# A change to a kernel

A Trainium2 kernel in raw Bass. Each change is traced through the code before it is run; then its result is given, and at the end why.

## The inputs

From the reference program:

~~~python
kernel_name = 'mk_conv_seq_d2_conv_nchw256_r2_c8f706'
~~~

The reference program's inputs, by name, type and shape:

~~~text
x: float32 [4, 128, 32, 32]
L0_conv_tm1_w: float32 [4, 128, 3, 3]
L0_conv_tm1_b: float32 [4]
L0_conv_tr1_w: float32 [2, 128, 3, 3]
L0_conv_tr1_b: float32 [2]
L0_conv_dcn1_w: float32 [128, 128, 3, 3]
L0_conv_bn1_g: float32 [128]
L0_conv_bn1_b: float32 [128]
L0_conv_tm2_w: float32 [4, 128, 3, 3]
L0_conv_tm2_b: float32 [4]
L0_conv_tr2_w: float32 [2, 128, 3, 3]
L0_conv_tr2_b: float32 [2]
L0_conv_dcn2_w: float32 [128, 128, 3, 3]
L0_conv_bn2_g: float32 [128]
L0_conv_bn2_b: float32 [128]
L1_conv_wq: float32 [16, 128]
L1_conv_bq: float32 [16]
L1_conv_wk: float32 [16, 128]
L1_conv_bk: float32 [16]
L1_conv_wv: float32 [128, 128]
L1_conv_bv: float32 [128]
L1_conv_gamma: float32 []
~~~

## The kernel

This version passes the check below. Parts that the changes do not touch are left out, as marked.

~~~python
import concourse.bass as bass
from concourse import mybir
from contextlib import ExitStack
def deform_resblock_attention(nc, x, tm_w, tm_b, tr_w, tr_b, dcn_w, bn_g, bn_b,
                              wq, bq, wk, bk, wv, bv, gamma, out, tables):
    f32, i32, bf16 = mybir.dt.float32, mybir.dt.int32, mybir.dt.bfloat16
    ALU, ACT, AX = mybir.AluOpType, mybir.ActivationFunctionType, mybir.AxisListType
    N, C, H, W = x.shape
    HW = H * W
    PIX = N * HW
    P = 128
    assert N * W == P and C == P
# ... lines 13 to 15 left out
    BANK = 512
    TS = HW // P
    TROWS = P // W
    GTILES = BANK // P
    IGROUPS = TS // GTILES
    GROUPS = N * IGROUPS
    GT = TAPS * GTILES
    ITILES = IGROUPS * GT
    TILES = GROUPS * GT
    DENSE_FROM = TAPS // 2
    DENSE = [2] * GROUPS
    MOST = max(DENSE)
    GATHER = [[k for k in range(TAPS) if not DENSE_FROM <= k < DENSE_FROM + d] for d in DENSE]
    STEPS = [len(taps) for taps in GATHER]
    FIRST = [sum(STEPS[:g]) for g in range(GROUPS + 1)]
    BLOCKS = [(g, s) for g in range(GROUPS) for s in range(STEPS[g])]
    NB = len(BLOCKS)
# ... lines 33 to 39 stand in the diff
    ST_RING = 6
    SEL_RING = 3
    PARTS = 3
    HK = PARTS * W
    ROUND = 12582912.0
    REACH = P - W
    BN_EPS = 1e-5
    D = wq.shape[0]
    LAYERS = 2
    BV = LAYERS * NOFF
    GAM = BV + C
    ROWLEN = GAM + 1
    Q_PARTS = "hhmmhl"
    K_PARTS = "hmhmlh"
    STACK = len(Q_PARTS) * D
    KROWS = STACK + 3
    PART_AT = {part: i * 2 * D for i, part in enumerate("hml")}
    COPIES = len(PART_AT)
    assert COPIES * 2 * D == STACK
    with ExitStack() as ctx:
        def sb(name, shape, dt=f32):
            return ctx.enter_context(nc.sbuf_tensor(name, shape, dt))
        def sem(name):
            return ctx.enter_context(nc.semaphore(name))
        X = sb("X", [P, PIX])
        A = [sb(f"A{l}", [P, PIX]) for l in range(LAYERS)]
# ... lines 66 to 93 left out
        HS = sb("HS", [HK, 2, MOST, 2, BANK], bf16)
        SEL = sb("SEL", [P, QT + 1, P], bf16)
        ST = sb("ST", [P, ST_RING, BANK])
        CTD = sb("CTD", [P, BANK])
        V = sb("V", [P, V_RING, GTILES, C])
        U = sb("U", [P, V_RING, GTILES, C])
        CT = sb("CT", [P, 2, BANK])
# ... lines 101 to 105 left out
        stats = sb("stats", [P, GROUPS, 6])
# ... lines 107 to 118 left out
        qk_T = sb("qk_T", [P, STACK])
        pick = sb("pick", [STACK, 2, STACK], bf16)
        wv_T = sb("wv_T", [P, C])
        cols_row = sb("cols_row", [1, 3, STACK])
        cols = sb("cols", [STACK, 3])
        nmax = sb("nmax", [P, N, TS])
        nmax_r = sb("nmax_r", [P, 2, TS])
        nmax_p = sb("nmax_p", [P, 2, 3, TS], bf16)
        einv = sb("einv", [P, N, TS])
        stacks = sb("stacks", [P, N, 2, HW], bf16)
        yT = ST[:, 0:2, :].rearrange("p r (t c) -> p (r t) c", c=C)
        dcn_nat = [A[1][:, l * C * TAPS:(l + 1) * C * TAPS] for l in range(LAYERS)]
        stack_words = stacks[:].rearrange("p n b k -> p (n b k)").bitcast(f32)
        off_nat = [A[1][0:NOFF, LAYERS * C * TAPS:(LAYERS + 1) * C * TAPS], stack_words[0:NOFF, 0:C * TAPS]]
        stack_tail = stack_words[:, C * TAPS:]
        HX = stack_tail[:, 0:2 * BANK].rearrange("p (r k) -> p r k", r=2)
        HATS = MOST * GTILES * 2 * W
        hatf, hatr = [stack_tail[:, 2 * BANK + j * HATS:2 * BANK + (j + 1) * HATS]
                      .rearrange("p (t a w) -> p t a w", a=2, w=W) for j in range(2)]
        F = A[1]
        probs = A[0][:].rearrange("p (r k) -> p r k", r=4)
        PRING = 4
        qk32 = XT[0:STACK, 0:TS, :].rearrange("p t k -> p (t k)")
        resid = XT[0:STACK, TS:2 * TS, :].rearrange("p t k -> p (t k)")
        pieces = XT[0:STACK, 2 * TS:2 * TS + TS // 2, :].rearrange("p t k -> p (t k)").bitcast(bf16)
        gflat = G[:].rearrange("p a b c -> p (a b c)")
        vT = gflat[:, 0:N * TS * (C + 1)].rearrange("p (n t c) -> p n t c", n=N, t=TS)
        parts = gflat[0:STACK, 5 * HW:5 * HW + HW // 2].bitcast(bf16)
        OUT = gflat[:, 6 * HW:7 * HW].rearrange("p (b k) -> p b k", b=2)
        seli = gflat[:, 0:(QT + 1) * P].bitcast(i32).rearrange("p (q j) -> p q j", j=P)
        bank = [ctx.enter_context(nc.psum_tensor(f"bank{i}", [P, BANK], f32))[:] for i in range(2)]
        pair = [ctx.enter_context(nc.psum_tensor(f"pair{i}", [P, 2 * BANK], f32)) for i in range(3)]
        bank += [pair[2][:, 0:BANK], pair[2][:, BANK:2 * BANK]]
        out_acc = bank[0:3]
# ... lines 153 to 156 left out
        conv_acc = pair[0][:, 0:BANK]
        dense_acc = pair[0][:, BANK:2 * BANK]
        hat_acc = pair[1][:, 0:BANK]
        job_acc = pair[1][:, BANK:2 * BANK]
# ... lines 161 to 203 left out
        misc_free = sem("misc_free")
        first_v = sem("first_v")
# ... lines 206 to 210 left out
        stack_first = sem("stack_first")
        pick_ready = sem("pick_ready")
        keymax_full = sem("keymax_full")
        keymax_free = sem("keymax_free")
        score_full = sem("score_full")
        max_split = sem("max_split")
        stack_full = sem("stack_full")
        expd = sem("expd")
        weighed = sem("weighed")
# ... lines 220 to 246 left out
        AHEAD = 2
        TURN_AT = {n: 2 + 2 * (n - AHEAD) for n in range(AHEAD, N)}
        SUMS_AT = {n: TURN_AT[N - 1] + 2 + 3 * (n - AHEAD) for n in range(AHEAD, N)}
        TURN_FIRST = {at: n for n, at in TURN_AT.items()}
        TURN_SECOND = {at + 1: n for n, at in TURN_AT.items()}
        PRODUCTS = {at: n for n, at in SUMS_AT.items()}
        SUM_X = {at + 1: n for n, at in SUMS_AT.items()}
        SUM_Y = {at + 2: n for n, at in SUMS_AT.items()}
        RELU = {at - 2: n for n, at in TURN_AT.items()}
        POSITIONS = max(SUM_Y) + 1
        WEIGHTS = {6: 1, POSITIONS + 1: 2, POSITIONS + 3: 3}
# ... lines 258 to 264 stand in the diff
            for at, count in enumerate(ROWS[g]):
                done = sum(ROWS[g][:at])
                USED[FIRST[g] - (g > 0) + at] = [(g, y) for y in range(done, done + count)]
        TAP_DONE = {i: (g, y // QT) for i, rows in USED.items() for g, y in rows if y % QT == QT - 1}
        def hat_op(i):
            g, s = BLOCKS[i]
            if g + 1 == GROUPS:
                return None
            return ({2: ("turn", 0), 3: ("spread", 0), 4: ("turn", 1), 6: ("spread", 1)} if g == 0 else
                    {0: ("turn", 0), 2: ("spread", 0), 4: ("turn", 1), 6: ("spread", 1)}).get(s)
        def hats_step(i):
            if i < 2:
                return 1, {0: "split", 1: "last"}[i]
            g, s = BLOCKS[i]
            if g + 2 >= GROUPS:
                return None, None
            return g + 2, {2: "first", 4: "split", 6: "last"}.get(s)
        def casts_step(i):
            if i < 2:
                return 1, {0: "top", 1: "middle"}[i]
            g, s = BLOCKS[i]
            if g + 2 >= GROUPS:
# ... lines 287 to 293 stand in the diff
            return (hat_acc if n < AHEAD else job_acc)[:, 0:TS * TAPS * NOFF]
        def setup_acc(i):
            return pair[0][:, BANK:2 * BANK] if i < 4 else job_acc
        def block_tile(i):
            g, s = BLOCKS[i]
# ... lines 299 to 316 stand in the diff
        def slot_max(n, step):
            return SLOT_MAX[n].get(step, ())
        def misc_jobs(n, step):
            return [job for job in MISC[n].get(step, ()) if job[1] < N]
        LAST_JOBS = [("y", N - 1, half) for half in range(2)]
# ... lines 322 to 360 stand in the diff
            def load_image(n):
                sp.dma_start(X[:, n * HW:(n + 1) * HW], x[n].rearrange("c h w -> c (h w)")).then_inc(x_in[n], 16)
            def load_dcn(m):
                sp.dma_start(dcn_nat[m][:], dcn_w[m].rearrange("o c i j -> o (c i j)")).then_inc(dcnw_in[m], 16)
            def write_table(l, n):
                sp.wait_ge(xt_dve, l * N + n + 1)
                sp.wait_ge(xt_act, l * N + n + 1)
                for s, (dy, dx) in enumerate(CORNERS):
                    first = TABLE_AT[n] + W + 1 - (dy * W + dx)
                    sp.dma_start(tables[min(n, 1)][first:first + HW, s * C:(s + 1) * C].rearrange("(t p) c -> p t c", p=P),
                                 XT[:, n * TS:(n + 1) * TS, :]).then_inc(table_out[l][n], 16)
# ... lines 372 to 404 left out
            for n in range(N):
                for half in range(2):
                    sp.wait_ge(out_ready, n * 2 + half + 1)
                    sp.dma_start(out[n].rearrange("c h w -> c (h w)")[:, half * BANK:(half + 1) * BANK],
# ... lines 409 to 412 left out
        def _(pool):
# ... lines 414 to 432 left out
            for j, held in enumerate((Q_PARTS, K_PARTS)):
                for b, part in enumerate(held):
                    at = PART_AT[part] + j * D
                    last = pool.tensor_copy(pick[:, j, b * D:(b + 1) * D], identb[0:STACK, at:at + D])
            last.then_inc(pick_ready, 1)
            for l in range(LAYERS):
                pool.wait_ge(fill_out, 16 * FILLS)
                for i, (g, s) in enumerate(BLOCKS):
# ... lines 441 to 446 left out
                    for r in range(GTILES):
# ... lines 448 to 450 left out
                        at = block_tile(i) + r
                        pool.indirect_dma_start(
                            G[:, i % UNITS, r, :], None, tables[min(n, 1)][:, :],
                            bass.IndirectOffsetOnAxis(rowi[:, at:at + 1], 0)) \
                            .then_inc(gathered[i % UNITS][r], 16)
            pool.wait_ge(turned_cp[1], NB)
            pool.memset(stacks[STACK:KROWS, :, 0, :], 1.0).then_inc(ones_ready, 1)
            pool.wait_ge(ones_ready, 1)
            pool.memset(vT[:, :, :, C:C + 1], 1.0).then_inc(ones_ready, 1)
            pool.wait_ge(ones_ready, 2)
        @block.scalar
        def _(act):
# ... lines 463 to 468 left out
            for l in range(LAYERS):
                def relu_input(n):
                    if l:
                        own = slice(n * HW, (n + 1) * HW)
                        act.activation(XN[1][:, own], A[0][:, own], ACT.Relu, bias=bn_shift,
                                       scale=bn_scale).then_inc(xn_ready, 1)
                def z_copy(n):
                    act.wait_ge(z_pe, l * N + n + 1)
                    act.copy(ZS[:].rearrange("p x t j -> p t x j"),
                             z_acc(n).rearrange("p (t x j) -> p t x j", t=TS, x=KH)).then_inc(z_act, 1)
                def u_copy(n):
                    act.wait_ge(u_pe, l * N + n + 1)
                    act.copy(US[:].rearrange("p t y j -> p (t y j)"), u_acc).then_inc(u_act, 1)
                def xt_copy(n):
# ... lines 483 to 485 left out
                    act.copy(XT[:, n * TS + 4:(n + 1) * TS, :], turn_acc(n, 1)[:]).then_inc(xt_act, 1)
                def setup(i):
                    act.wait_ge(setup_pe, i + 1)
                    if i == 0:
                        act.copy(off_T[0][:], setup_acc(i)[:, 0:TAPS * NOFF])
                        act.copy(rowb[:, 0:NOFF], setup_acc(i)[:, 128:128 + NOFF])
                    elif i < 7:
                        m, third = divmod(i - 1, 3)
                        k0, k1 = (0, 4, 8, 9)[third:third + 2]
                        act.copy(dcn_T[m][:, k0:k1, :].rearrange("p k o -> p (k o)"), setup_acc(i)[:, 0:(k1 - k0) * P])
                    else:
                        act.copy(off_T[1][:], setup_acc(i)[:, 0:TAPS * NOFF])
                        act.copy(rowb[:, NOFF:ROWLEN], setup_acc(i)[:, 128:128 + ROWLEN - NOFF])
                        act.copy(wv_T[:], setup_acc(i)[:, 384:512])
                        act.copy(cols[:], setup_acc(i)[0:STACK, 60:63])
                        for j in range(2):
                            at = 320 + j * 32
                            act.copy(qk_T[:].rearrange("p (c j d) -> p c j d", j=2, d=D)[:, :, j, :],
                                     setup_acc(i)[:, at:at + D].unsqueeze(1).broadcast_to([P, COPIES, D]))
                    act.drain().then_inc(setup_cp, 1)
                if l:
                    act.wait_ge(norm_ready, 1)
                    act.wait_ge(acc_cp[0], GROUPS)
# ... lines 509 to 535 left out
                def hats_top(g):
# ... lines 537 to 540 left out
                    act.copy(HP[:, g % 2, 0:tiles, :, 0, :].rearrange("p t a w -> p (t a) w"),
                             hatf[:, 0:tiles].rearrange("p t a w -> p (t a) w")).then_inc(hats_high[l], 1)
                def hats_middle(g):
                    act.wait_ge(hats_rest[l], g + 1)
                    tiles = DENSE[g] * GTILES
                    act.copy(HP[:, g % 2, 0:tiles, :, 1, :].rearrange("p t a w -> p (t a) w"),
                             hatr[:, 0:tiles].rearrange("p t a w -> p (t a) w")).then_inc(hats_mid[l], 1)
                def hats_copy(g, j):
                    act.wait_ge(hats_turned[l], TAP0[g] + j + 1)
                    act.copy(HS[:, g % 2, j, :, :].rearrange("q a p -> q (a p)"),
                             hat_acc.bitcast(bf16)[0:HK, :]).then_inc(hs_ready[l], 1)
                def column_copy(g, j):
# ... lines 553 to 556 left out
                    act.copy(HX[:, d % 2, :], hat_acc).then_inc(hx_ready[l], 1)
                def dense_copy(g, j):
# ... lines 559 to 562 left out
                    act.copy(CTD[:], dense_acc).then_inc(dense_cp[l], 1)
                def group_copy(g):
                    act.wait_ge(conv_mm[l], FIRST[g + 1])
                    act.copy(A[l][:, g * BANK:(g + 1) * BANK], conv_acc).then_inc(acc_cp[l], 1)
# ... lines 567 to 576 left out
                for i, (g, s) in enumerate(BLOCKS):
# ... lines 578 to 580 left out
                    act.copy(CT[:, i % 2, :], turn_bank).then_inc(turned_cp[l], 1)
                    if i + 3 < NB:
                        if BLOCKS[i + 3][1] == 0 and BLOCKS[i + 3][0] % IGROUPS == 0:
                            act.wait_ge(wgt_ready, l * N + BLOCKS[i + 3][0] // IGROUPS + 1)
                        scale(i + 3, range(0, GTILES // 2))
                    if i and hat_op(i - 1):
                        what, j = hat_op(i - 1)
                        (hats_copy if what == "turn" else column_copy)(BLOCKS[i - 1][0] + 1, j)
# ... lines 589 to 594 left out
                    made, what = casts_step(i)
                    if what == "top":
                        hats_top(made)
                    if what == "middle":
# ... lines 599 to 609 left out
                group_copy(GROUPS - 1)
                act.wait_ge(var_ready, l + 1)
                act.sqrt(root, veps).then_inc(root_ready, 1)
            act.activation(warm[:], ones[:, 0:1], ACT.Exp)
            act.wait_ge(norm_ready, 2)
            def relu(n):
                for half in range(2):
                    own = slice(n * HW + half * BANK, n * HW + (half + 1) * BANK)
                    act.wait_ge(res_add, 2 * n + half + 1)
                    act.activation(F[:, own], F[:, own], ACT.Relu, bias=bn_shift).then_inc(f_ready, 1)
            def cols_of(half):
                return slice(half * BANK, (half + 1) * BANK) if half is not None else slice(0, HW)
            def misc_copy(job):
                what, n, half = job
                if what == "p":
# ... lines 625 to 627 left out
                    act.activation(qk32[:, cols_of(half)], job_bank(job)[0:STACK], ACT.Identity,
                                   bias=cols[:, 0:1]).then_inc(qk_cp, 1)
                    if n:
                        act.wait_ge(qk_cp, 2 * n + half + 1)
                        act.sem_inc(misc_free, 1)
                if what in "qk" and (n or what == "q"):
                    act.wait_ge(misc_full, JOB[job] + 1)
                    act.copy(stacks[0:STACK, n, "qk".index(what), cols_of(half)],
                             job_bank(job)[0:STACK]).then_inc(stack_ready, 1)
                    if n:
                        act.wait_ge(stack_ready, 2 + 4 * (n - 1) + 2 * "qk".index(what) + half + 1)
                        act.sem_inc(misc_free, 1)
            def high(n, half=None):
                act.wait_ge(qk_cp, 2 * n + (half if half is not None else 1) + 1)
                if n:
                    act.wait_ge(pieces_ready, piece_no(n - 1, 1) + 1)
                act.copy(parts[:, cols_of(half)], qk32[:, cols_of(half)]).then_inc(part_cast, 1)
# ... lines 645 to 654 stand in the diff
                    act.wait_ge(misc_full, JOB["y", n - 1, 1] + 1)
                for t in range(YD, TS):
# ... lines 657 to 672 stand in the diff
                high(0, half)
            for half in range(2):
                middle(0, half)
            for half in range(2):
                misc_copy(("q", 0, half))
            relu(1)
# ... lines 679 to 699 stand in the diff
                    for job in misc_jobs(n, step):
                        misc_copy(job)
                    if n + 1 < N and step == SPLIT + 1:
                        rows_copy(n + 1)
                    high_at, middle_at = (4, 5) if n == 0 else (1, 3)
                    if n + 2 < N and step == high_at:
                        high(n + 2)
                    if n + 2 < N and step == middle_at:
                        middle(n + 2)
                    if n + 1 < N and step == TS - 1:
                        exps(n + 1, 0)
# ... lines 711 to 714 left out
        def _(dve):
            steps = [0]
            def step(instruction):
                steps[0] += 1
                instruction.then_inc(dve_step, 1)
                dve.wait_ge(dve_step, steps[0])
# ... lines 721 to 734 left out
            def tile_range(n0, n1):
                return slice(n0 * ITILES, n1 * ITILES)
            def positions(n0, n1):
                tiles = tile_range(n0, n1)
                off = OFT[:, n0:n1, :, :].rearrange("p n t j -> p j (n t)")
                cur = slice(n0 * TS, n1 * TS)
# ... lines 741 to 743 left out
                dve.tensor_tensor(rowpos[:, :, 0, cur], base[:, :, cur], off[:, 0:4:2], ALU.subtract)
                dve.tensor_copy(rowpos[:, :, 1, cur], base[:, :, cur])
                step(dve.tensor_tensor(rowpos[:, :, 2, cur], base[:, :, cur], off[:, 0:4:2], ALU.add))
                for a in range(2):
# ... lines 748 to 751 left out
                    dve.tensor_tensor(dst[:, 0], src, cross, ALU.subtract)
# ... lines 753 to 755 left out
            def sample_rows(n0, n1):
# ... lines 757 to 762 left out
                for n in range(n0, n1):
                    own = tile_range(n, n + 1)
                    last = dve.tensor_scalar(rowi[:, own], rowf[:, own], float(TABLE_AT[n] + W + 1), None, ALU.add)
                last.then_inc(rows_ready, 1)
            def bilinear_weights(n):
                tiles = tile_range(n, n + 1)
                step(dve.tensor_tensor(dist[:, 0], pos[:, :, tiles], low[:, :, tiles], ALU.subtract))
# ... lines 770 to 779 left out
            for l in range(LAYERS):
# ... lines 781 to 803 left out
                positions(1, AHEAD)
                sample_rows(1, AHEAD)
                dve.wait_ge(wgt_ready, l * N + 1)
                def corner_sums(i):
                    for r in range(GTILES):
                        tile = block_tile(i) + r
                        dve.wait_ge(gathered[i % UNITS][r], gathers(l, i))
                        dve.wait_ge(scaled[l], GTILES * i + r + 1)
                        for corner_no, to in ((1, V), (2, U)):
                            last = dve.scalar_tensor_tensor(
                                to[:, i % V_RING, r, :], G[:, i % UNITS, r, corner_no * C:(corner_no + 1) * C],
# ... lines 815 to 821 stand in the diff
                def hats_first(g):
                    tiles = DENSE[g] * GTILES
                    at = g * GT + DENSE_FROM * GTILES
                    hat2 = hatf[:, 0:tiles].rearrange("p t a w -> p (t a) w")
                    step(dve.tensor_tensor(
                        hatf[:, 0:tiles],
                        pos[:, :, at:at + tiles].rearrange("p a t -> p t a").unsqueeze(3)
                        .broadcast_to([P, tiles, 2, W]),
                        grid_w[:].unsqueeze(1).unsqueeze(1).broadcast_to([P, tiles, 2, W]), ALU.subtract))
                    step(dve.scalar_tensor_tensor(hat2, hat2, -1.0, hat2, ALU.mult, ALU.max))
                    dve.tensor_scalar(hat2, hat2, 1.0, -1.0, ALU.min, ALU.add).then_inc(hats_full[l], 1)
                def hats_split(g):
# ... lines 834 to 836 left out
                    dve.tensor_tensor(hatr[:, 0:tiles].rearrange("p t a w -> p (t a) w"),
                                      hatf[:, 0:tiles].rearrange("p t a w -> p (t a) w"),
                                      HP[:, g % 2, 0:tiles, :, 0, :].rearrange("p t a w -> p (t a) w"),
                                      ALU.subtract).then_inc(hats_rest[l], 1)
                def hats_last(g):
# ... lines 842 to 844 left out
                    dve.tensor_tensor(HP[:, g % 2, 0:tiles, :, 2, :].rearrange("p t a w -> p (t a) w"),
                                      hatr[:, 0:tiles].rearrange("p t a w -> p (t a) w"),
                                      HP[:, g % 2, 0:tiles, :, 1, :].rearrange("p t a w -> p (t a) w"),
                                      ALU.subtract).then_inc(hats_ready[l], 1)
# ... lines 849 to 857 left out
                def group_stats(g):
                    dve.wait_ge(acc_cp[l], g + 1)
                    dve.bn_stats(stats[:, g, :], A[l][:, g * BANK:(g + 1) * BANK]).then_inc(acc_stats[l], 1)
# ... lines 861 to 869 left out
                for i, (g, s) in enumerate(BLOCKS):
# ... lines 871 to 873 left out
                    if more:
                        if BLOCKS[i + 2][1] == 0 and BLOCKS[i + 2][0] % IGROUPS == 0:
                            dve.wait_ge(wgt_ready, l * N + BLOCKS[i + 2][0] // IGROUPS + 1)
# ... lines 877 to 881 left out
                    made, what = hats_step(i)
                    if what == "first":
                        hats_first(made)
                    if what == "split":
                        hats_split(made)
                    if what == "last":
# ... lines 888 to 898 left out
                group_stats(GROUPS - 1)
                dve.wait_ge(acc_stats[l], GROUPS)
# ... lines 901 to 912 left out
                dve.tensor_tensor(bn_shift, bn[l][:, 1:2], mscale, ALU.subtract).then_inc(norm_ready, 1)
            dve.wait_ge(norm_ready, LAYERS)
            dve.wait_ge(acc_cp[1], GROUPS)
            def add_residual(n):
                for half in range(2):
                    own = slice(n * HW + half * BANK, n * HW + (half + 1) * BANK)
                    dve.scalar_tensor_tensor(F[:, own], F[:, own], bn_scale, X[:, own], ALU.mult,
                                             ALU.add).then_inc(res_add, 1)
            def cols_of(half):
                return slice(half * BANK, (half + 1) * BANK) if half is not None else slice(0, HW)
            def take_high(n, half=None):
                at = cols_of(half)
                dve.wait_ge(part_cast, cast_no(n, half or 0) + 1)
                dve.scalar_tensor_tensor(resid[:, at], parts[:, at], cols[:, 1:2], qk32[:, at],
                                         ALU.mult, ALU.add).then_inc(resid_ready, 1)
            def take_middle(n, half=None):
                at = cols_of(half)
                dve.wait_ge(part_cast, cast_no(n, 2 + half if half is not None else 1) + 1)
                if n:
                    dve.wait_ge(misc_full, JOB["k", n - 1, 1] + 1)
                dve.scalar_tensor_tensor(pieces[:, at], parts[:, at], cols[:, 2:3], resid[:, at],
                                         ALU.mult, ALU.add).then_inc(pieces_ready, 1)
            def first_stack(half):
                dve.wait_ge(misc_full, JOB["k", 0, half] + 1)
                dve.tensor_copy(stacks[0:STACK, 0, 1, cols_of(half)],
                                job_bank(("k", 0, half))[0:STACK]).then_inc(stack_first, 1)
            def key_max(n, t):
# ... lines 940 to 956 stand in the diff
                    tiles = min(3, TS - t)
                    sums = out_acc[t // 3][:, 0:tiles * (C + 1)].rearrange("p (t c) -> p t c", c=C + 1)[:, :, C]
                    dve.reciprocal(einv[:, n, t:t + tiles], sums).then_inc(einv_ready, 1)
                dve.wait_ge(einv_ready, 3 * (n + 1))
                for t in range(YD):
                    dve.tensor_scalar(yT[:, t, :], out_tile(t)[:, 0:C], einv[:, n, t:t + 1], None,
                                      ALU.mult).then_inc(y_ready, 1)
            def misc_copy(job):
                what, n, half = job
                if what == "v":
                    dve.wait_ge(misc_full, JOB[job] + 1)
                    dve.tensor_tensor(vT[:, n, 4 * half:4 * half + 4, 0:C],
                                      job_bank(job).rearrange("p (t c) -> p t c", c=C),
                                      rowb[:, BV:BV + C].unsqueeze(1).broadcast_to([P, 4, C]),
                                      ALU.add).then_inc(misc_free if n else first_v, 1)
                if what == "y":
# ... lines 973 to 975 left out
                    dve.scalar_tensor_tensor(OUT[:, half, :], job_bank(job), rowb[:, GAM:GAM + 1],
                                             F[:, n * HW + half * BANK:n * HW + (half + 1) * BANK],
                                             ALU.mult, ALU.add).then_inc(out_ready, 1)
                    dve.wait_ge(out_ready, 2 * n + half + 1)
                    dve.sem_inc(misc_free, 1)
            add_residual(0)
            add_residual(1)
            for half in range(2):
                take_high(0, half)
            for half in range(2):
# ... lines 986 to 1010 stand in the diff
                        split_max(n + 1)
                    for job in misc_jobs(n, at):
                        misc_copy(job)
                    high_at, middle_at = (4, 5) if n == 0 else (2, 4)
                    if n + 2 < N and at == high_at:
                        take_high(n + 2)
                    if n + 2 < N and at == middle_at:
                        take_middle(n + 2)
                    if n + 3 < N and at == 4:
                        add_residual(n + 3)
            normalise(N - 1)
            for job in LAST_JOBS:
                misc_copy(job)
        @block.tensor
        def _(pe):
# ... lines 1026 to 1035 left out
            for l in range(LAYERS):
                def turn_input(n, half):
                    if n >= AHEAD:
                        if half:
                            pe.wait_ge(xt_dve, l * N + n + 1)
                        elif n > AHEAD:
                            pe.wait_ge(xt_act, l * N + n)
                    elif l * N + n:
# ... lines 1044 to 1052 left out
                def products(n, half):
                    if half == 0:
# ... lines 1055 to 1059 left out
                        elif n > AHEAD:
                            pe.wait_ge(off_ready, l * N + n)
                        elif l and n == 0:
# ... lines 1063 to 1085 left out
                def setup(i):
# ... lines 1087 to 1101 left out
                    elif i < SETUPS - 1:
                        m, third = divmod(i - 1, 3)
# ... lines 1104 to 1106 left out
                    else:
                        pe.wait_ge(small_in, 16 * SMALL)
                        pe.wait_ge(consts_dve, 2 + MASKS)
                        for j in range(3):
                            pe.matmul(setup_acc(i)[0:STACK, 60 + j:61 + j], cols_row[:, j, :], ones[:, 0:1],
# ... lines 1112 to 1133 left out
                    turn_input(0, 1)
                    products(0, 0)
                    products(0, 1)
                    sum_x(0)
                    sum_y(0)
                for n in range(1, AHEAD):
                    image_in(n)
                    turn_input(n, 0)
                    turn_input(n, 1)
                    products(n, 0)
                    products(n, 1)
# ... lines 1145 to 1151 stand in the diff
                        pe.wait_ge(corner[l], GTILES * (i + 1))
                    if i:
                        pe.wait_ge(turned_cp[l], i)
                    for r in range(GTILES):
                        to = turn_bank[:, r * P:(r + 1) * P]
                        last = pe.matmul(to, V[:, i % V_RING, r, :], ident, start=True, stop=by_dve, is_transpose=True)
                        if not by_dve:
                            last = pe.matmul(to, U[:, i % V_RING, r, :], ident, start=False, stop=True,
                                             is_transpose=True)
                    last.then_inc(turned[l], 1)
                def turn_hats(g, j):
# ... lines 1163 to 1179 left out
                def spread_rows(g, y):
                    j, t = divmod(y, QT)
# ... lines 1182 to 1187 left out
                def use_dense(g, y):
                    j, t = divmod(y, QT)
# ... lines 1190 to 1203 left out
                def conv(i):
                    g, s = BLOCKS[i]
# ... lines 1206 to 1208 left out
                    pe.matmul(conv_acc, dcn_T[l][:, GATHER[g][s], :], CT[:, i % 2, :], start=(s == 0),
                              stop=(s == STEPS[g] - 1)).then_inc(conv_mm[l], 1)
# ... lines 1211 to 1226 left out
                for i, (g, s) in enumerate(BLOCKS):
# ... lines 1228 to 1249 left out
                    if hat_op(i):
                        what, j = hat_op(i)
                        (turn_hats if what == "turn" else spread_columns)(g + 1, j)
# ... lines 1253 to 1257 left out
            pe.wait_ge(acc_cp[1], GROUPS)
            pe.wait_ge(identb_ready, 1)
            def misc_job(job):
                what, n, half = job
                to = job_bank(job)
                if misc_uses(job) > 0:
                    pe.wait_ge(misc_free, misc_uses(job))
                if what == "p":
                    if n == 1:
                        if half == 0:
                            pe.wait_ge(stack_ready, 2)
                        else:
                            pe.wait_ge(stack_first, 2)
                    pe.wait_ge(f_ready, 2 * n + half + 1)
                    last = pe.matmul(to[0:STACK], qk_T[:], F[:, n * HW + half * BANK:n * HW + (half + 1) * BANK],
                                     start=True, stop=True)
                elif what in "qk":
                    pe.wait_ge(pieces_ready, piece_no(n, half) + 1)
                    last = pe.matmul(to[0:STACK], pick[:, "qk".index(what), :],
                                     pieces[:, half * BANK:(half + 1) * BANK], start=True, stop=True)
                elif what == "v":
                    for j in range(4):
                        at = n * HW + (4 * half + j) * P
                        last = pe.matmul(to[:, j * P:(j + 1) * P], F[:, at:at + P], wv_T[:], start=True, stop=True)
                else:
                    pe.wait_ge(y_ready, n * YD + min(4 * half + 4, YD))
                    if half:
                        pe.wait_ge(y_act, (n + 1) * (TS - YD))
                    last = transposes(to, [yT[:, 4 * half + j, :] for j in range(4)])
                last.then_inc(misc_full, 1)
            def key_scores(n, t):
                if t == 0:
                    pe.wait_ge(stack_ready, 2 + 4 * n)
# ... lines 1291 to 1353 stand in the diff
            warm_up(3, misc[:])
            pe.wait_ge(pick_ready, 1)
            for job in FIRST_JOBS[4:]:
                misc_job(job)
            key_scores(0, 0)
            key_scores(0, 1)
# ... lines 1360 to 1397 stand in the diff
                        key_scores(n + 1, t)
                    for job in jobs:
                        misc_job(job)
            for job in LAST_JOBS:
                misc_job(job)
_LAYER = ['tm{}_w', 'tm{}_b', 'tr{}_w', 'tr{}_b', 'dcn{}_w', 'bn{}_g', 'bn{}_b']
_ATTN = ['wq', 'bq', 'wk', 'bk', 'wv', 'bv', 'gamma']
def kernel(**inputs):
    import numpy as _np
    import concourse.bacc as _bacc
    from concourse import mybir as _mybir
# ... lines 1409 to 1427 left out
~~~

## The check

Each version is built for the chip and then run in the instruction-level simulator with its race detector on. The run must end, and the outputs must be finite and agree with the reference within bounds. A version can fail by a data race, a semaphore race, a deadlock, NaN or inf, wrong values, a read of memory that it has not written, or a refusal by the build. The simulator fills memory that was never written with NaN and refuses most reads of bytes that still belong to an earlier tile.

## Change 1, to the kernel above

~~~diff
--- before.py
+++ after.py
@@ -33,7 +33,7 @@
     TAP0 = [sum(DENSE[:g]) for g in range(GROUPS + 1)]
     NT = TAP0[GROUPS]
     QT = TS
-    ADD_STEPS = (1, 3, 5)
+    ADD_STEPS = [(1, 3, 5)] * (GROUPS - 1) + [tuple(range(STEPS[GROUPS - 1]))]
     CORNERS = [(0, 0), (0, 1), (1, 0), (1, 1)]
     UNITS = 4
     V_RING = 4
@@ -258,7 +258,7 @@
         LATE_SETUP = {POSITIONS + 1 + i: 4 + i for i in range(4)}
         SETUPS = 8
         assert POSITIONS < FIRST[3] and max(WEIGHTS) + 3 < FIRST[4]
-        ROWS = [[2, 3, 3, 3, 3, 2] if g == 0 else [2, 2, 2, 2, 3, 3, 2] for g in range(GROUPS)]
+        ROWS = [[2, 3, 3, 3, 3, 2]] + [[2, 2, 2, 2, 3, 3, 2]] * (GROUPS - 2) + [[3, 3, 2, 3, 3, 2]]
         USED = {}
         for g in range(GROUPS):
             assert sum(ROWS[g]) == QT * DENSE[g]
@@ -287,7 +287,7 @@
                 return None, None
             return g + 2, {3: "top", 5: "middle"}.get(s)
         def added(i):
-            return sum(s in ADD_STEPS for g, s in BLOCKS[:i])
+            return sum(s in ADD_STEPS[g] for g, s in BLOCKS[:i])
         def turn_acc(n, half):
             return xt_acc[half] if n < AHEAD else job_acc
         def z_acc(n):
@@ -299,18 +299,17 @@
             return g * GT + GATHER[g][s] * GTILES
         def gathers(l, i):
             return 16 * (l * len(range(i % UNITS, NB, UNITS)) + i // UNITS + 1)
-        HALVES = 2 * TS
         FIRST_JOBS = [("p", 0, 0), ("p", 0, 1), ("v", 0, 0), ("v", 0, 1),
                       ("q", 0, 0), ("k", 0, 0), ("q", 0, 1), ("k", 0, 1)]
         START_JOBS = [("p", 1, 0), ("p", 1, 1)]
-        MISC = {0: {0: (("q", 1, 0), ("q", 1, 1)), 1: (("k", 1, 0), ("k", 1, 1)), 2: (("p", 2, 0),),
+        MISC = {0: {0: (("q", 1, 0), ("q", 1, 1), ("k", 1, 0)), 1: (("k", 1, 1),), 2: (("p", 2, 0),),
                     3: (("p", 2, 1),), 4: (("v", 1, 0),), 5: (("v", 1, 1),),
                     6: (("q", 2, 0), ("q", 2, 1)), 7: (("k", 2, 0), ("k", 2, 1))}}
         for n in range(1, N):
             MISC[n] = {0: (("p", n + 2, 0), ("p", n + 2, 1)), 1: (("v", n + 1, 0),), 2: (("v", n + 1, 1),),
                        3: (("y", n - 1, 0),), 4: (("y", n - 1, 1),), 5: (("q", n + 2, 0), ("q", n + 2, 1)),
                        6: (("k", n + 2, 0), ("k", n + 2, 1))}
-        SLOT_MAX = [{2: (0, 1), 3: (2, 3), 4: (4, 5), 5: (6, 7)},
+        SLOT_MAX = [{1: (0,), 2: (1, 2), 3: (3,), 4: (4, 5), 5: (6, 7)},
                     {0: (0,), 1: (1, 2), 2: (3,), 3: (4, 5), 4: (6,), 5: (7,)},
                     {0: (0, 1), 1: (2, 3), 2: (4,), 3: (5,), 4: (6,), 5: (7,)}, {}]
         SPLIT = 5
@@ -322,39 +321,35 @@
         JOBS = FIRST_JOBS + START_JOBS + [j for n in range(N) for step in range(TS) for j in misc_jobs(n, step)] \
             + LAST_JOBS
         JOB = {job: i for i, job in enumerate(JOBS)}
-        TWO_BANKS = 6
         OWN_BANK = {("q", 0, 0): pair[0][:, 0:BANK], ("k", 0, 0): pair[0][:, BANK:2 * BANK],
                     ("q", 0, 1): out_acc[2][:]}
         for half in range(2):
             OWN_BANK["p", 0, half] = pair[1][:, half * BANK:(half + 1) * BANK]
             OWN_BANK["v", 0, half] = out_acc[half][:]
-        for what in "pqk":
-            OWN_BANK[what, 1, 0] = out_acc[2][:]
+        OWN_BANK["p", 1, 0] = out_acc[2][:]
+        for half in range(2):
+            OWN_BANK["q", 1, half] = pair[0][:, half * BANK:(half + 1) * BANK]
         OWN_BANK["y", N - 1, 1] = pair[1][:, 0:BANK]
         def job_bank(job):
             return OWN_BANK[job] if job in OWN_BANK else misc[:]
         def misc_uses(job):
             uses = JOB[job] - len(FIRST_JOBS)
-            return uses - 1 if uses < TWO_BANKS or job == LAST_JOBS[1] else uses
-        def pass_no(n, j):
-            return j if n == 0 else HALVES + (n - 1) * TS + j
+            if job[:2] == ("q", 1):
+                return 0
+            if job == ("k", 1, 0):
+                return len(START_JOBS)
+            return uses - 1 if job in START_JOBS or job == LAST_JOBS[1] else uses
         def cast_no(n, i):
             return i if n == 0 else 4 + 2 * (n - 1) + i
         def piece_no(n, i=0):
             return i if n == 0 else n + 1
         def max_no(n, t):
-            return (t if t < 4 else t + 1) if n == 0 else TS + 2 + (n - 1) * (TS + 1) + t
-        def rows_no(n, half):
-            return 5 * half + 4 if n == 0 else max_no(n, TS)
-        def prob_slot(n, j):
-            if n == 0:
-                return probs[:, j % HALVES // 2 % PRING, j % 2 * BANK:(j % 2 + 1) * BANK]
-            return probs[:, ((n - 1) * TS + j) % PRING, :]
+            return n * (TS + 1) + t
         YD = 2 * 3
         def out_tile(t):
             return out_acc[t // 3][:, (t % 3) * (C + 1):(t % 3 + 1) * (C + 1)]
         def keymax_pair(n, t):
-            return pair[t % 2 if n == 0 and t < 4 else 0]
+            return pair[t % 2 if n == 0 else 0]
         block = ctx.enter_context(nc.Block())
         @block.sync
         def _(sp):
@@ -645,10 +640,9 @@
             def middle(n, half=None):
                 act.wait_ge(resid_ready, piece_no(n, half) + 1)
                 act.copy(parts[:, cols_of(half)], resid[:, cols_of(half)]).then_inc(part_cast, 1)
-            def rows_copy(n, half=None):
-                act.wait_ge(keymax_full, rows_no(n, half) + 1)
-                act.copy(stacks[STACK:KROWS, n, 1, cols_of(half)], pair[0][STACK:KROWS, cols_of(half)]) \
-                    .then_inc(stack_full, 1)
+            def rows_copy(n):
+                act.wait_ge(keymax_full, max_no(n, TS) + 1)
+                act.copy(stacks[STACK:KROWS, n, 1, :], pair[0][STACK:KROWS, :]).then_inc(stack_full, 1)
             def normalise(n):
                 act.wait_ge(einv_ready, 3 * (n + 1))
                 if n:
@@ -657,16 +651,11 @@
                     act.activation(yT[:, t, :], out_tile(t)[:, 0:C], ACT.Copy,
                                    scale=einv[:, n, t:t + 1]).then_inc(y_act, 1)
             def exps(n, j):
-                i = pass_no(n, j)
+                i = n * TS + j
                 act.wait_ge(score_full, i + 1)
-                if n == 0:
-                    if j >= TS:
-                        act.wait_ge(weighed, j - TS + 1)
-                    act.activation(prob_slot(0, j), pair[1][:, j % 2 * BANK:(j % 2 + 1) * BANK],
-                                   ACT.Exp).then_inc(expd, 1)
-                else:
-                    act.wait_ge(weighed, i - PRING + 1 if n > 1 or j >= PRING else TS + 2 * j + 2)
-                    act.activation(prob_slot(n, j), pair[1][:], ACT.Exp).then_inc(expd, 1)
+                if i >= PRING:
+                    act.wait_ge(weighed, i - PRING + 1)
+                act.activation(probs[:, i % PRING, :], pair[1][:], ACT.Exp).then_inc(expd, 1)
             relu(0)
             for half in range(2):
                 misc_copy(("p", 0, half))
@@ -679,21 +668,14 @@
             for job in START_JOBS:
                 misc_copy(job)
             high(1)
-            rows_copy(0, 0)
+            rows_copy(0)
             exps(0, 0)
+            middle(1)
             for n in range(N):
                 for step in range(TS):
                     if n and step == 0:
                         normalise(n - 1)
-                    if n == 0:
-                        exps(0, 2 * step + 1)
-                        if step == 0:
-                            middle(1)
-                        if step + 1 < TS:
-                            exps(0, 2 * step + 2)
-                        if step == 1:
-                            rows_copy(0, 1)
-                    elif step + 1 < TS:
+                    if step + 1 < TS:
                         exps(n, step + 1)
                     if n == 0 and step == 0:
                         relu(2)
@@ -815,7 +797,7 @@
                                 wgt[:, tile:tile + 1, corner_no], to[:, i % V_RING, r, :], ALU.mult, ALU.add)
                         last.then_inc(corner[l], 1)
                 def add_halves(i):
-                    if BLOCKS[i][1] in ADD_STEPS:
+                    if BLOCKS[i][1] in ADD_STEPS[BLOCKS[i][0]]:
                         dve.wait_ge(corner[l], GTILES * (i + 1))
                         dve.tensor_tensor(V[:, i % V_RING], V[:, i % V_RING], U[:, i % V_RING], ALU.add) \
                             .then_inc(halves_added[l], 1)
@@ -940,17 +922,16 @@
                 dve.wait_ge(keymax_full, max_no(n, t) + 1)
                 dve.tensor_reduce(nmax[:, n, t:t + 1], keymax_pair(n, t)[:], axis=AX.X, op=ALU.max,
                                   negate=True).then_inc(keymax_free, 1)
-            def split_max(n, half=None):
-                own = slice(half * 4, half * 4 + 4) if half is not None else slice(0, TS)
-                dve.wait_ge(keymax_free, n * TS + own.stop)
+            def split_max(n):
+                dve.wait_ge(keymax_free, n * TS + TS)
                 b = n % 2
-                step(dve.tensor_copy(nmax_p[:, b, 0, own], nmax[:, n, own]))
-                step(dve.tensor_tensor(nmax_r[:, b, own], nmax[:, n, own], nmax_p[:, b, 0, own], ALU.subtract))
-                step(dve.tensor_copy(nmax_p[:, b, 1, own], nmax_r[:, b, own]))
-                dve.tensor_tensor(nmax_p[:, b, 2, own], nmax_r[:, b, own], nmax_p[:, b, 1, own],
+                step(dve.tensor_copy(nmax_p[:, b, 0, :], nmax[:, n, :]))
+                step(dve.tensor_tensor(nmax_r[:, b, :], nmax[:, n, :], nmax_p[:, b, 0, :], ALU.subtract))
+                step(dve.tensor_copy(nmax_p[:, b, 1, :], nmax_r[:, b, :]))
+                dve.tensor_tensor(nmax_p[:, b, 2, :], nmax_r[:, b, :], nmax_p[:, b, 1, :],
                                   ALU.subtract).then_inc(max_split, 1)
             def normalise(n):
-                dve.wait_ge(weighed, pass_no(n + 1, 0))
+                dve.wait_ge(weighed, (n + 1) * TS)
                 if n:
                     dve.wait_ge(misc_full, JOB["y", n - 1, 1] + 1)
                 for t in range(0, TS, 3):
@@ -986,25 +967,19 @@
                 take_middle(0, half)
             for half in range(2):
                 first_stack(half)
-            for t in range(4):
+            for t in range(TS):
                 key_max(0, t)
-            split_max(0, 0)
+            split_max(0)
             for half in range(2):
                 misc_copy(("v", 0, half))
             take_high(1)
-            key_max(0, 4)
             for n in range(N):
                 for at in range(TS):
                     if n and at == 0:
                         normalise(n - 1)
                     if n == 0 and at == 0:
                         take_middle(1)
-                        key_max(0, 5)
-                        key_max(0, 6)
                         add_residual(2)
-                    if n == 0 and at == 1:
-                        key_max(0, 7)
-                        split_max(0, 1)
                     for t in slot_max(n, at):
                         key_max(n + 1, t)
                     if n + 1 < N and at == SPLIT:
@@ -1145,7 +1120,7 @@
                     sum_x(n)
                     sum_y(n)
                 def turn(i):
-                    by_dve = BLOCKS[i][1] in ADD_STEPS
+                    by_dve = BLOCKS[i][1] in ADD_STEPS[BLOCKS[i][0]]
                     if by_dve:
                         pe.wait_ge(halves_added[l], added(i + 1))
                     else:
@@ -1291,63 +1266,50 @@
                     pe.wait_ge(stack_first, 1)
                     if n:
                         pe.wait_ge(stack_full, n + 1)
-                elif n or t > 4:
+                elif n:
                     pe.wait_ge(keymax_free, n * TS + t)
-                elif t == 4:
-                    pe.wait_ge(stack_first, 2)
-                    pe.wait_ge(stack_full, 1)
                 elif t > 1:
                     pe.wait_ge(keymax_free, t - 1)
+                    if t == 4:
+                        pe.wait_ge(stack_first, 2)
                 for half in range(2):
                     last = pe.matmul(keymax_pair(n, t)[:, half * BANK:(half + 1) * BANK],
                                      stacks[0:STACK, n, 1, t * P:(t + 1) * P],
                                      stacks[0:STACK, n, 0, half * BANK:(half + 1) * BANK], start=True, stop=True)
                 last.then_inc(keymax_full, 1)
-            def max_rows(n, half=None):
-                pe.wait_ge(max_split, half + 1 if n == 0 else n + 2)
-                for t in range(4 * half, 4 * half + 4) if n == 0 else range(TS):
+            def max_rows(n):
+                pe.wait_ge(max_split, n + 1)
+                for t in range(TS):
                     last = pe.matmul(pair[0][STACK:KROWS, t * P:(t + 1) * P], nmax_p[:, n % 2, :, t], identb[:],
                                      start=True, stop=True)
                 last.then_inc(keymax_full, 1)
             def scores(n, j):
-                i = pass_no(n, j)
-                if j == 0 or n == 0 and j == TS:
-                    pe.wait_ge(stack_full, n + 2 if n or j else 1)
+                i = n * TS + j
+                if j == 0:
+                    pe.wait_ge(stack_full, n + 1)
                     pe.wait_ge(ones_ready, 2)
-                if n:
+                if i:
                     pe.wait_ge(expd, i)
-                    for half in range(2):
-                        last = pe.matmul(pair[1][:, half * BANK:(half + 1) * BANK],
-                                         stacks[0:KROWS, n, 0, j * P:(j + 1) * P],
-                                         stacks[0:KROWS, n, 1, half * BANK:(half + 1) * BANK], start=True, stop=True)
-                else:
-                    if j > 1:
-                        pe.wait_ge(expd, j - 1)
-                    half, tile = divmod(j, TS)
-                    last = pe.matmul(pair[1][:, j % 2 * BANK:(j % 2 + 1) * BANK],
-                                     stacks[0:KROWS, 0, 0, tile * P:(tile + 1) * P],
-                                     stacks[0:KROWS, 0, 1, half * BANK:(half + 1) * BANK], start=True, stop=True)
+                for half in range(2):
+                    last = pe.matmul(pair[1][:, half * BANK:(half + 1) * BANK],
+                                     stacks[0:KROWS, n, 0, j * P:(j + 1) * P],
+                                     stacks[0:KROWS, n, 1, half * BANK:(half + 1) * BANK], start=True, stop=True)
                 last.then_inc(score_full, 1)
             def weigh(n, j, half):
-                pe.wait_ge(expd, pass_no(n, j) + 1)
-                tile = j % TS
-                if n == 0:
-                    half = j // TS
-                    if j == 0:
-                        pe.wait_ge(first_v, 2)
-                    if j == TS:
-                        pe.wait_ge(misc_free, TWO_BANKS)
+                pe.wait_ge(expd, n * TS + j + 1)
+                if n == 0 and j == 0:
+                    pe.wait_ge(first_v, 2)
+                    pe.wait_ge(misc_free, len(START_JOBS))
                 for t in range(half * 4, half * 4 + 4):
                     if n and j == 0:
                         if t < YD:
                             pe.wait_ge(y_ready, (n - 1) * YD + (t // 3 + 1) * 3)
                         else:
                             pe.wait_ge(y_act, n * (TS - YD))
-                    at = t % 4 if n == 0 else t
                     last = pe.matmul(out_acc[t // 3][:, (t % 3) * (C + 1):(t % 3 + 1) * (C + 1)],
-                                     prob_slot(n, j)[:, at * P:(at + 1) * P], vT[:, n, tile, :],
-                                     start=(tile == 0 and t % 3 == 0), stop=(tile == TS - 1), skip_group_check=True)
-                if half or n == 0:
+                                     probs[:, (n * TS + j) % PRING, t * P:(t + 1) * P], vT[:, n, j, :],
+                                     start=(j == 0 and t % 3 == 0), stop=(j == TS - 1), skip_group_check=True)
+                if half:
                     last.then_inc(weighed, 1)
             for job in FIRST_JOBS[:4]:
                 misc_job(job)
@@ -1360,38 +1322,24 @@
             for i, job in enumerate(START_JOBS):
                 key_scores(0, 2 + i)
                 misc_job(job)
-            max_rows(0, 0)
+            for t in range(4, TS):
+                key_scores(0, t)
+            max_rows(0)
             scores(0, 0)
-            key_scores(0, 4)
             for n in range(N):
                 for step in range(TS):
                     maxes = list(slot_max(n, step))
                     jobs = list(misc_jobs(n, step))
-                    if n == 0:
-                        scores(0, 2 * step + 1)
-                        weigh(0, 2 * step, 0)
-                    else:
-                        if step + 1 < TS:
-                            scores(n, step + 1)
-                        if step == 0 and jobs:
-                            misc_job(jobs.pop(0))
-                        weigh(n, step, 0)
+                    if step + 1 < TS:
+                        scores(n, step + 1)
+                    if jobs[1:] and (n or step):
+                        misc_job(jobs.pop(0))
+                    weigh(n, step, 0)
                     if n + 1 < N and step == TS - 1:
                         scores(n + 1, 0)
-                    if n == 0 and step < 2:
-                        key_scores(0, (5, 7)[step])
                     if maxes:
                         key_scores(n + 1, maxes.pop(0))
-                    if n == 0:
-                        if step + 1 < TS:
-                            scores(0, 2 * step + 2)
-                        weigh(0, 2 * step + 1, 0)
-                        if step == 0:
-                            key_scores(0, 6)
-                        if step == 1:
-                            max_rows(0, 1)
-                    else:
-                        weigh(n, step, 1)
+                    weigh(n, step, 1)
                     if n + 1 < N and step == SPLIT + 1:
                         max_rows(n + 1)
                     for t in maxes:
~~~

### Trace

1. The diff, in order.
 - `ADD_STEPS` becomes a list per group; the last group takes all its steps. It touches V, U, `halves_added`, and `added`, `add_halves`, `turn`.
 - `ROWS` of the last group becomes `[3, 3, 2, 3, 3, 2]`; it touches `USED` and `TAP_DONE`.
 - `MISC[0]`: `("k", 1, 0)` moves to step 0 and `("k", 1, 1)` stays alone at step 1. `SLOT_MAX[0]` now starts at step 1 with `(0,)`.
 - `OWN_BANK`: q of image 1 goes to the two halves of `pair[0]`, and k of image 1 goes to `misc`. `misc_uses` is rewritten.
 - `pass_no`, `rows_no`, `prob_slot` are gone; `max_no` is `n * 9 + t`; `keymax_pair` alternates for all eight tiles of image 0.
 - ACT: `rows_copy`, `exps` and the start of the loop are unified for all images.
 - DVE: `split_max`, `normalise`, and image 0's eight `key_max` calls before the loop.
 - PE: `turn`, `key_scores`, `max_rows`, `scores`, `weigh` and the main loop's order.

2. Constants. `QT + 1`, `nmax` and `HW // P` with two 512-wide halves per image give HW = 1024 and TS = 8. N = 4 fits `N * W == P` with W = 32. Hence IGROUPS = 2, GROUPS = 8, and with TAPS = 9 and two dense taps STEPS is 7 each, NB = 56.

3. `ADD_STEPS` and `ROWS`. The list has 7 tuples `(1,3,5)` plus `(0..6)`. `added(56)` = 7*3 + 7 = 28, and `add_halves(i)` tests the same membership, giving 28 increments. `turn(49)` waits for `added(50)` = 22, the increment of block 49. With `by_dve`, `stop=by_dve` closes the lone V transpose. Does the row sum hold? 3+3+2+3+3+2 = 16 = `QT * DENSE`. The positions run 48..53, and the taps end at 50 and 53, where formerly they ended at 51 and 54. HX for tap 1 is copied at i = 49, ahead of its first use, DVE's `product` at i = 50. The placement calls of `add_halves` are left out; nothing printed contradicts it.

4. Image 0 key maxima. PE: `key_scores(0,0)` on `pair[0]` waits for `stack_ready` 2 and `stack_first` 1. Tile 1 goes to `pair[1]`. Tile 2 waits for `keymax_free` 1, tile 3 for 2, tile 4 for 3 and `stack_first` 2, tile 7 for 6. Each wait covers the previous tile of the same pair. `max_rows(0)` waits for `max_split` 1, and `split_max(0)` waits for `keymax_free` 8, so both pairs have been read. `scores(0,0)` then waits for `stack_full` 1 from `rows_copy(0)`. No cycle is visible here: `key_max` 0..7 stands before `split_max(0)` on DVE, and PE issues all eight before `max_rows`.

5. Banks of image 1's jobs. `("q",1,0)` and `("q",1,1)` write `pair[0]` with no `misc_free` wait. Could `rows_copy(0)` still be reading it? PE has already passed `stack_full` 1 in `scores(0,0)`, so that copy is complete. `("k",1,0)` in `misc` waits for `misc_free` 2, the increments of p 1,0 and p 1,1, which ACT makes first and in order; `misc` is free then. `("k",1,1)` has JOB 13 and waits for 5: p, p, q, q, k. These close.

6. Position of the first image-1 key score. In the PE loop at n = 0, step = 0: `jobs` = q10, q11, k10. The condition `if jobs[1:] and (n or step)` is false, since n and step are both 0. `maxes` is empty. After `weigh(0,0,1)` the tail `for job in jobs` issues q10, q11, k10. `q10` needs `pieces_ready` 3 from `take_middle(1)`; ACT's `middle(1)` precedes its loop and DVE's `take_middle(1)` stands at n = 0, at = 0, so these run.

7. PE loop at n = 0, step = 1. `maxes` = [0] and `jobs` = [k11]. `scores(0,2)` is issued. `jobs[1:]` is `[]`, so nothing is popped. `weigh(0,1,0)` follows. Then `if maxes: key_scores(n + 1, maxes.pop(0))` issues `key_scores(1, 0)`. Only after it come `weigh(0,1,1)` and `for job in jobs: misc_job(job)`, which holds k11.

8. Does `key_scores(1,0)` need k11? With t == 0 it executes `pe.wait_ge(stack_ready, 2 + 4 * n)`, which for image 1 is 6. The increments: `misc_copy` increments `stack_ready` under `if what in "qk" and (n or what == "q")`. For image 0 that is q00 and q01: 2. For image 1 q10, q11, k10 bring it to 5. The sixth is k11. The numbering is confirmed by ACT's own wait `2 + 4 * (n - 1) + 2 * "qk".index(what) + half + 1`: 5 for k10 and 6 for k11.

9. Can the sixth increment arrive otherwise? ACT's `misc_copy(("k",1,1))` begins with `act.wait_ge(misc_full, JOB[job] + 1)` = 14. `misc_full` is incremented once per `misc_job` on PE; after k10 (JOB 12) it stands at 13. The 14th is k11's matmul, behind PE's blocked wait in the same stream. So PE waits for ACT and ACT waits for PE. The before version had the first key tile at step 2, after k10 and k11 of step 1, so the loop order did not close a cycle there.

10. Could another PE path issue k11 earlier? `FIRST_JOBS` and `START_JOBS` do not contain it, and `MISC[0][1]` is its only entry. The pop before `weigh` would need at least two jobs in the step. DVE waits too: its `key_max(1,0)` at step 1 needs `keymax_full` from the blocked matmul. ACT may finish `exps(0,2)` and then stands at `misc_copy`.

11. Remaining places. `exps` waits for `weighed` i - 3 once i >= 4, matching the ring of 4. `weigh(0,0,0)` waits for `first_v` 2 and `misc_free` 2, so `out_acc[2]` has been read by the p10 copy. `normalise(0)` waits for `weighed` 8, and eight second halves give it. No earlier ordering fault appears in the printed lines.

12. Weighing. The bank moves of steps 4 and 5 are closed by named waits. The cycle of steps 7 to 9 depends on no timing: PE requires `stack_ready` 6 before issuing the only job that can yield it. The run is expected to stop in image 0, step 1 of the attention loop, before any output is written, with PE, ACT and DVE waiting.

Verdict before the run: it deadlocks (chance of passing: 3 in 100).

### Result

The version deadlocked.

~~~text
DeadlockException: Deadlock detected!
simulate(): machine quiescent with 18 timeline(s) still parked — deadlock:
  core 0 I-11716: parked on SemWait { wait: SyncWait { sync_type: semaphore, id: 182, ant_name: Some("stack_ready"), wait_mode: sem_ge_imm, wait_value: Some(6), wait_reg: None }, receive_overhead_ns: 12 }
  core 0 I-12376: parked on SemWait { wait: SyncWait { sync_type: semaphore, id: 96, ant_name: Some("barrier_Pool_Activation_PE_DVE_SP_gather"), wait_mode: sem_ge_imm, wait_value: Some(4), wait_reg: None }, receive_overhead_ns: 8 }
  core 0 I-129: parked on SemWait { wait: SyncWait { sync_type: semaphore, id: 195, ant_name: Some("out_ready"), wait_mode: sem_ge_imm, wait_value: Some(1), wait_reg: None }, receive_overhead_ns: 0 }
  core 0 I-4707: parked on SemWait { wait: SyncWait { sync_type: semaphore, id: 175, ant_name: Some("misc_full"), wait_mode: sem_ge_imm, wait_value: Some(14), wait_reg: None }, receive_overhead_ns: 8 }
  core 0 I-8206: parked on SemWait { wait: SyncWait { sync_type: semaphore, id: 185, ant_name: Some("keymax_full"), wait_mode: sem_ge_imm, wait_value: Some(10), wait_reg: None }, receive_overhead_ns: 7 }
[cut]
~~~

## Trying a fix

Step 8 found it: PE is parked on `stack_ready` 6 in `key_scores(1, 0)`, ACT on `misc_full` 14, DVE on `keymax_full` 10. The same early key score hides a stale count: `stack_full` `n + 1`, although image 0 now makes only one `rows_copy`; `n` is needed.

~~~diff
--- before.py
+++ after.py
@@ -1266,5 +1266,5 @@
                     pe.wait_ge(stack_first, 1)
                     if n:
-                        pe.wait_ge(stack_full, n + 1)
+                        pe.wait_ge(stack_full, n)
                 elif n:
                     pe.wait_ge(keymax_free, n * TS + t)
@@ -1333,5 +1333,5 @@
                     if step + 1 < TS:
                         scores(n, step + 1)
-                    if jobs[1:] and (n or step):
+                    if jobs[1:] and (n or step) or (n, step) == (0, 1):
                         misc_job(jobs.pop(0))
                     weigh(n, step, 0)
~~~

k of image 1, half 1, now goes out before `weigh(0, 1, 0)`; its `misc_free` 5 comes from ACT's step 0, so `stack_ready` reaches 6. `stack_full` 1, 2, 3 then precede the key scores of images 1, 2, 3 and still cover the reads of `pair[0]` by `rows_copy`. `JOBS` keeps its order. The remaining risk is a race or value fault later in the attention loop, which the run has not reached; the printed waits show none. Chance of passing: 88 in 100.

The patched version passed the check.

The check passed with both hunks, so no deadlock, race or wrong value remained for it to find; the patched version was not run on a chip. The patch cures the fault. It keeps tile 0 of image 1 in step 1 and gives up only the place of `("k", 1, 1)` behind both halves of `weigh` there. Neither hunk was run alone, so the second cycle, over `stack_full`, rests on the code.

## Why change 1 failed

The rule comes from the code: an in-order stream cannot wait for what it issues later. Before the change, `SLOT_MAX[0]` began in step 2, behind all four q and k jobs of image 1.

The second cycle has the same form. The second increment of `stack_full` now comes from `rows_copy(1)`, which needs `max_rows(1)`, later on PE than `key_scores(1, 0)`. The two half copies of image 0 used to supply it. A wait for `n` still orders the tile after the previous image's `rows_copy` has read `pair[0]`. A chip would hang too: the Trainium skill's "Debugging Trainium Hangs" lists unsatisfiable semaphore waits as a cause (not run).

The trace in hindsight. The forecast of the trace was right, and steps 7 to 9 decided it. The trace omitted one thing: it never tested `pe.wait_ge(stack_full, n + 1)` against the increments of `rows_copy` for image 0, now one where there were two, a second certain cycle by the code, which the patched version does not have. Step 3 left the placement of `add_halves` to left-out lines. The failing run got beyond both layers, so no deadlock arose there, and the patched version's pass settles their values within the check's bounds.

To carry over. When jobs and tiles move between slots of a hand-ordered engine stream, check that no wait on that stream needs, directly or through other engines, something that the same stream issues only later. When a copy split in two is merged into one, recount every wait on its semaphore.
